# A change to a kernel

A Trainium2 kernel in Tile for eight cores. Each change is traced through the code before it is run; then its result is given, and at the end why.

## The inputs

From the reference program:

~~~python
kernel_name = 'mk_adaln_d1_jaxref_r4_85f897'
~~~

The reference program's inputs, by name, type and shape, before any split over the cores:

~~~text
L0_attn_x: bfloat16 [1, 2048, 1024]
L0_attn_Wq: bfloat16 [1024, 1024]
L0_attn_Wk: bfloat16 [1024, 256]
L0_attn_Wv: bfloat16 [1024, 256]
L0_attn_Wo: bfloat16 [1024, 1024]
L0_ffn_route_w: bfloat16 [8, 1024]
L0_ffn_A: bfloat16 [8, 16, 1024]
L0_ffn_Bw: bfloat16 [8, 1024, 16]
L0_c: bfloat16 [1, 1024]
L0_wmod: bfloat16 [1024, 6144]
~~~

## The kernel

This version passes the check below.

~~~python
from contextlib import ExitStack
import numpy as np
import concourse.bass as bass
from concourse import mybir
F32 = mybir.dt.float32
BF = mybir.dt.bfloat16
FP16 = mybir.dt.float16
U32 = mybir.dt.uint32
ACT = mybir.ActivationFunctionType
ALU = mybir.AluOpType
AX = mybir.AxisListType
ET = mybir.EngineType
PSUM = bass.MemoryType.PSUM
GROUPS = [list(range(8))]
MESH = ("core_a", "core_b", "hbm")
SCALE = 1.0 / float(np.sqrt(32.0))
STAND = 3.3 / (0.7978845608 * 32.0)
NC = 8
CT = 256
TK = 32
def input_shard_spec():
    return {
        "L0_attn_Wq": (None, MESH),
        "L0_attn_Wk": (None, MESH),
        "L0_attn_Wv": (None, MESH),
    }
def _tables():
    import ml_dtypes
    bf = ml_dtypes.bfloat16
    inv = (1.0 / 500000.0 ** (np.arange(0, 32, 2, dtype=np.float32) / 32)).astype(np.float32)
    fr = np.outer(np.arange(2048, dtype=np.float32), inv).astype(np.float32)
    c, s = np.cos(fr), np.sin(fr)
    cc = np.concatenate([c, c], 1).reshape(16, 128, 32).transpose(1, 0, 2)
    ss = np.concatenate([s, s], 1).reshape(16, 128, 32).transpose(1, 0, 2)
    rope = np.stack([cc, ss], 2).reshape(128, 16 * 2 * 32).astype(np.float16)
    eye = np.eye(128, dtype=np.float32)
    i = np.arange(128)
    pm = 0.25 * np.concatenate([i[:, None] // 4 == i[None, :] // 4, i[:, None] % 32 == i[None, :] % 32], 1)
    pm = np.ascontiguousarray(pm).astype(np.float32)
    iota = np.tile(np.arange(8, dtype=np.float32), (128, 1))
    f32c = np.ascontiguousarray(np.concatenate([eye, iota], 1)).astype(np.float32)
    km = np.where(i[None, :] < i[:, None], -1e30, 0.0)
    bfc = np.concatenate([km, eye, km.T], 1).astype(bf)
    return dict(rope=rope, pm=pm, f32c=f32c, bfc=bfc, eyeh=eye.astype(np.float16))
def kernel(tc, ins, outs):
    nc = tc.nc
    tb = {k: nc.inline_tensor(v, name="k_" + k) for k, v in _tables().items()}
    with ExitStack() as st:
        _body(tc, nc, ins, outs[0], tb, st)
def _after(tc, inst, dep):
    tc.add_manual_dep(inst.ins, dep.ins.name, mybir.DependencyInfo(
        mybir.DependencyClass.Sync, mybir.DependencyReason.DATA), reason="order")
def _body(tc, nc, ins, out, tb, st):
    x = ins["L0_attn_x"]
    cst = st.enter_context(tc.sbuf_pool(name="cst", bufs=1))
    big = st.enter_context(tc.sbuf_pool(name="big", bufs=1))
    wk = st.enter_context(tc.sbuf_pool(name="wk", bufs=3))
    ppool = st.enter_context(tc.sbuf_pool(name="pp", bufs=6))
    ps_s = st.enter_context(tc.tile_pool(name="ps_s", bufs=2, space=PSUM))
    ps_v = st.enter_context(tc.tile_pool(name="ps_v", bufs=1, space=PSUM))
    ps_m = st.enter_context(tc.tile_pool(name="ps_m", bufs=3, space=PSUM))
    def mm(shape, dt, name):
        return ps_m.tile(shape, dt, tag="mm", name=name)
    hold = [0]
    def take():
        while hold[0] >= 2:
            yield -1
        hold[0] += 1
    def free():
        hold[0] -= 1
    startup = ExitStack()
    startup.enter_context(tc.manual_schedule(engines={ET.PE, ET.Activation, ET.DVE, ET.Pool, ET.SP}))
    nc.scalar.preload_act_table_set("natural_log_exp_and_others")
    pid = nc.sync.partition_id()
    cb_ = cst.tile([128, 8], BF, name="c_in")
    nc.scalar.dma_start(out=cb_[:], in_=ins["L0_c"][0, :].rearrange("(p k) -> p k", k=8))
    pmt = cst.tile([128, 2, 128], F32, name="pmt")
    nc.scalar.dma_start(out=pmt[:].rearrange("p a b -> p (a b)"), in_=tb["pm"][:, :])
    idh = cst.tile([128, 128], FP16, name="idh")
    nc.scalar.dma_start(out=idh[:], in_=tb["eyeh"][:, :])
    wm = big.tile([128, 6, 8, 128], BF, name="wm")
    wmv = ins["L0_wmod"].rearrange("(p k) (m c) -> p k m c", k=8, m=6)
    def load_wm(m):
        return nc.sync.dma_start(out=wm[:, m], in_=wmv[:, :, m, bass.ds(pid * 128, 128)])
    xo = big.tile([128, NC, 256], BF, name="xo")
    xv = x[0].rearrange("(c s) (h d) -> h s c d", c=NC, h=4)
    xa = big.tile([128, NC, 256], BF, name="xa")
    xav = x[0].rearrange("(c r t) (h f) -> r (t h) c f", c=NC, r=8, h=4)
    def load_xa(a, b):
        return nc.sync.dma_start(out=xa[:, a:b, :], in_=xav[bass.ds(pid, 1), :, a:b, :].rearrange("o p c f -> (o p) c f"))
    load_xa(0, 1)
    load_wm(1)
    load_wm(0)
    wqkv = big.tile([128, 8, 192], BF, name="wqkv")
    nc.sync.dma_start(out=wqkv[:, :, 0:128], in_=ins["L0_attn_Wq"].rearrange("(k p) n -> p k n", p=128))
    nc.sync.dma_start(out=wqkv[:, :, 128:160], in_=ins["L0_attn_Wk"].rearrange("(k p) n -> p k n", p=128))
    nc.sync.dma_start(out=wqkv[:, :, 160:192], in_=ins["L0_attn_Wv"].rearrange("(k p) n -> p k n", p=128))
    rope = cst.tile([128, 16, 2, 32], FP16, name="rope")
    nc.sync.dma_start(out=rope[:].rearrange("p t a d -> p (t a d)"), in_=tb["rope"][:, :])
    fc = cst.tile([128, 136], F32, name="fc")
    bfc = cst.tile([128, 384], BF, name="bfc")
    nc.sync.dma_start(out=bfc[:], in_=tb["bfc"][:, :])
    def late0(dep):
        _after(tc, load_xa(1, 4), dep)
        _after(tc, nc.sync.dma_start(out=fc[:], in_=tb["f32c"][:, :]), dep)
        _after(tc, load_xa(4, 8), dep)
    eyef, iota8 = fc[:, 0:128], fc[:, 128:136]
    kmask, idb, qmask = bfc[:, 0:128], bfc[:, 128:256], bfc[:, 256:384]
    wo = big.tile([128, 8, 1024], BF, name="wo")
    an = big.tile([128, 1024], BF, name="an")
    rn = big.tile([8, 1024], BF, name="rn")
    bwn = big.tile([128, 8, 8, 16], BF, name="bwn")
    def late1(dep):
        for m in (2, 4, 3, 5):
            _after(tc, load_wm(m), dep)
        _after(tc, nc.sync.dma_start(out=an[:], in_=ins["L0_ffn_A"].rearrange("e r d -> (e r) d")), dep)
        _after(tc, nc.sync.dma_start(out=rn[:], in_=ins["L0_ffn_route_w"][:, :]), dep)
    def late2(dep):
        for h in range(4):
            _after(tc, nc.sync.dma_start(out=xo[32 * h:32 * h + 32, :, :], in_=xv[h, bass.ds(pid * TK, TK), :, :]), dep)
        wov = ins["L0_attn_Wo"].rearrange("(k p) n -> p k n", p=128)
        bwv = ins["L0_ffn_Bw"].rearrange("e (j p) r -> p e j r", p=128)
        for k in range(8):
            _after(tc, nc.sync.dma_start(out=bwn[:, k], in_=bwv[:, k]), dep)
        for k in range(8):
            _after(tc, nc.sync.dma_start(out=wo[:, k], in_=wov[:, k]), dep)
    q4s = [big.tile([128, 2, 4, 64], FP16, name=f"q4_{c}") for c in range(NC)]
    k4s = [big.tile([128, 2, 2, 64], FP16, name=f"k4_{c}") for c in range(NC)]
    V = big.tile([128, 16, 33], BF, name="V")
    ones = cst.tile([128, 128], F32, name="ones")
    onesh = cst.tile([128, 128], FP16, name="onesh")
    half = cst.tile([128, 2], F32, name="half")
    Lst = cst.tile([128, NC, 8], F32, name="Lst")
    nc.gpsimd.memset(half[:, 0:1], -0.5)
    nc.gpsimd.memset(half[:, 1:2], 0.5)
    nc.gpsimd.memset(onesh[:], 0.0)
    nc.gpsimd.memset(onesh[0:1, :], 1.0)
    wb = cst.tile([128, 192], FP16, name="wb")
    nc.gpsimd.memset(wb[:], 0.0)
    ab = cst.tile([128, 144], FP16, name="ab")
    nc.gpsimd.memset(ab[:], 0.0)
    nc.gpsimd.memset(V[:, :, 32:33], 1.0)
    nc.gpsimd.memset(ones[:], 1.0)
    def init_qk(c):
        nc.gpsimd.memset(q4s[c][:, :, :, 32:64], 0.0)
        nc.gpsimd.memset(k4s[c][:, :, :, 32:33], 1.0)
        nc.gpsimd.memset(k4s[c][:, :, :, 33:64], 0.0)
    kT2 = big.tile([128, 2, 2048], FP16, name="kT2")
    nc.vector.memset(kT2[64:128, 0, :], 0.0)
    nc.vector.memset(kT2[0:64, 1, :], 0.0)
    for c in range(NC):
        init_qk(c)
    scs = cst.tile([128, 8, 3], BF, name="scs")
    def silu_c():
        cf = cst.tile([128, 8], F32, name="cf")
        nc.vector.tensor_copy(cf[:], cb_[:])
        ce = cst.tile([128, 8], F32, name="ce")
        nc.scalar.activation(ce[:], cf[:], ACT.Exp, scale=-1.0)
        yield
        nc.vector.tensor_scalar(ce[:], ce[:], 1.0, None, op0=ALU.add)
        nc.vector.reciprocal(ce[:], ce[:])
        nc.vector.tensor_tensor(cf[:], cf[:], ce[:], op=ALU.mult)
        res = cst.tile([128, 8], F32, name="res")
        nc.vector.tensor_copy(scs[:, :, 0], cf[:])
        nc.vector.tensor_tensor(res[:], cf[:], scs[:, :, 0], op=ALU.subtract)
        yield
        nc.vector.tensor_copy(scs[:, :, 1], res[:])
        nc.vector.tensor_tensor(res[:], res[:], scs[:, :, 1], op=ALU.subtract)
        nc.vector.tensor_copy(scs[:, :, 2], res[:])
        yield
    def mods(ms, tag, out_m):
        n = len(ms)
        pm = mm([128, n, 3], F32, "pm" + tag)
        for i, m in enumerate(ms):
            for k in range(8):
                nc.tensor.matmul(pm[:, i, :], lhsT=wm[:, m, k, :], rhs=scs[:, k, :],
                                 start=(k == 0), stop=(k == 7))
        if tag == "a":
            yield
        mod1 = cst.tile([128, n], F32, name="mod1" + tag)
        red = nc.vector.tensor_reduce(mod1[:], pm[:], axis=AX.X, op=ALU.add)
        if tag == "a":
            late0(red)
        mod = cst.tile([128, 8, n], F32, name="mod" + tag)
        with tc.collective(replica_groups=GROUPS, shared_outs=[mod[:]], sems=1, stream="m" + tag) as cc:
            (recv,) = cc.sems
            inc = cc.remote_dma_broadcast_einops(mod[:], mod1[:], remote_sem=recv, repeat="R p f -> S p R f")
            cc.wait_inc(recv, inc, acquire=[mod[:]])
        out_m.update({m: mod[:, :, i] for i, m in enumerate(ms)})
        yield 0
    def ln_stats(srcs, tag, w):
        n = len(srcs)
        st6 = wk.tile([128, n, 6], F32, tag="st6" + tag, name="st6" + tag)
        mv = wk.tile([128, 2, n], F32, tag="mv" + tag, name="mv" + tag)
        for i, src in enumerate(srcs):
            nc.vector.bn_stats(st6[:, i, :], src)
            nc.vector.bn_aggr(mv[:, :, i], st6[:, i, :])
        return mv
    def ln_mean(mv, tag, w):
        n = mv.shape[2]
        pl = mm([128, 2, n], F32, "pl")
        nc.tensor.matmul(pl[:].rearrange("p a n -> p (a n)"), lhsT=pmt[:, w, :], rhs=mv[:].rearrange("p a n -> p (a n)"),
                         start=True, stop=True)
        ms = wk.tile([128, 2, n], F32, tag="ms" + tag, name="ms" + tag)
        nc.vector.tensor_copy(ms[:], pl[:])
        d = wk.tile([128, n], F32, tag="d" + tag, name="d" + tag)
        nc.vector.tensor_tensor(d[:], mv[:, 0, :], ms[:, 0, :], op=ALU.subtract)
        nc.vector.tensor_tensor(d[:], d[:], d[:], op=ALU.mult)
        return ms, d
    def ln_rstd(ms, d, tag, w):
        n = d.shape[1]
        pl2 = mm([128, n], F32, "pl2")
        nc.tensor.matmul(pl2[:], lhsT=pmt[:, w, :], rhs=d[:], start=True, stop=True)
        rs = wk.tile([128, n], F32, tag="rs" + tag, name="rs" + tag)
        nc.vector.scalar_tensor_tensor(rs[:], pl2[:], 1e-5, ms[:, 1, :], op0=ALU.add, op1=ALU.add)
        nc.gpsimd.tensor_tensor(rs[:], rs[:], half[:, 0:1].to_broadcast([128, n]), op=ALU.pow)
        return rs
    def xhat(src, ms, rs, i, tag, eng=None):
        xh = wk.tile([128, 256], FP16, tag="xh" + tag, name="xh" + tag, bufs=8 if tag == "1" else 2)
        (eng or nc.vector).tensor_scalar(xh[:], src, ms[:, 0, i:i + 1], rs[:, i:i + 1], op0=ALU.subtract, op1=ALU.mult)
        return xh
    def xh_transposed(xh, dst, order, act=False):
        pt = mm([128, 2, 128], FP16, "pth")
        for k in range(2):
            nc.tensor.transpose(pt[:, k, :], xh[:, k * 128:(k + 1) * 128], idh[:])
        (nc.scalar.copy if act else nc.vector.tensor_copy)(dst.rearrange("p (h k) t -> p k h t", h=4),
                              pt[:].rearrange("p k (%s) -> p k h t" % order, h=4))
    gathered = set()
    hTg = [big.tile([128, 8, 8, TK], FP16, name=f"hTg{c}") for c in range(NC)]
    hown = [big.tile([128, 8, TK], FP16, name=f"hown{c}") for c in range(NC)]
    def send_h(c):
        g = hTg[c]
        with tc.collective(replica_groups=GROUPS, shared_outs=[g[:]], sems=1, stream=f"h{c % 2}") as cc:
            (recv,) = cc.sems
            inc = cc.remote_dma_broadcast_einops(g[:], hown[c][:], remote_sem=recv, repeat="R p k t -> S p k R t")
            cc.wait_inc(recv, inc, acquire=[g[:]])
        gathered.add(c)
    def ln1(cs, send=True):
        n = len(cs)
        t = "n%d" % n
        st6 = wk.tile([128, n, 6], F32, tag="st6" + t, name="st6" + t)
        mv = wk.tile([128, 2, n], F32, tag="mv" + t, name="mv" + t)
        for i, c in enumerate(cs):
            nc.vector.bn_stats(st6[:, i, :], xa[:, c, :])
            nc.vector.bn_aggr(mv[:, :, i], st6[:, i, :])
            yield 1
        ms, d = ln_mean(mv, t, 0)
        yield 2
        rs = ln_rstd(ms, d, t, 0)
        yield 2
        if cs[0] == 4:
            nb = wk.tile([128, n], F32, tag="nb", name="nb")
            nc.vector.scalar_tensor_tensor(nb[:], ms[:, 0, :], -1.0, rs[:], op0=ALU.mult, op1=ALU.mult)
            xhs = []
            for i, c in enumerate(cs):
                xh = wk.tile([128, 256], FP16, tag="xh1", name="xh1", bufs=8)
                nc.scalar.activation(xh[:], xa[:, c, :], ACT.Identity, scale=rs[:, i:i + 1], bias=nb[:, i:i + 1])
                xhs.append(xh)
                yield 1
        else:
            xhs = [xhat(xa[:, c, :], ms, rs, i, "1") for i, c in enumerate(cs)]
        yield 2
        for i, c in enumerate(cs):
            xh_transposed(xhs[i], hown[c][:], "t h", cs[0] == 4)
            if send:
                send_h(c)
            yield 1
    P = {}
    M2 = {}
    def prep_post():
        def gate(raw, name):
            sg = cst.tile([128, 8], F32, name=name + "_s")
            nc.vector.tensor_scalar(sg[:], raw, 0.0, 2.0, op0=ALU.is_ge, op1=ALU.mult)
            mg = cst.tile([128, 8], F32, name=name + "_m")
            nc.vector.tensor_scalar(mg[:], raw, -1.0, None, op0=ALU.mult)
            nc.vector.tensor_tensor(mg[:], mg[:], raw, op=ALU.max)
            nc.vector.tensor_scalar(mg[:], mg[:], 0.25, None, op0=ALU.max)
            nc.vector.tensor_scalar(sg[:], sg[:], -1.0, None, op0=ALU.add)
            nc.vector.tensor_tensor(mg[:], mg[:], sg[:], op=ALU.mult)
            return mg
        arr = big.tile([128, 8, 136], BF, name="arr")
        pa = mm([128, 8, 128], BF, "pa")
        for k in range(8):
            nc.tensor.transpose(pa[:, k, :], an[:, k * 128:(k + 1) * 128], idb)
        nc.scalar.copy(arr[:, :, 0:128], pa[:])
        yield 1
        pr = mm([128, 8, 8], BF, "pr")
        for k in range(8):
            nc.tensor.transpose(pr[:, k, :], rn[:, k * 128:(k + 1) * 128], idb[0:8, 0:8])
        nc.vector.tensor_copy(arr[:, :, 128:136], pr[:])
        yield 2
        ga = gate(M2[2], "ga")
        gab = big.tile([128, 256], F32, name="gab")
        yield from take()
        pg = mm([128, 256], F32, "pg")
        for h in range(4):
            dg = wk.tile([128, 2, 128], F32, tag="dg", name="dg")
            for k in range(2):
                nc.scalar.activation(dg[:, k, :], eyef, ACT.Copy, scale=ga[:, h * 2 + k:h * 2 + k + 1])
            yield 2
            nc.tensor.matmul(pg[32 * h:32 * h + 32, :], lhsT=ones[:, 0:32], rhs=dg[:].rearrange("p a b -> p (a b)"),
                             start=True, stop=True, tile_position=(0, 32 * h), skip_group_check=True)
        nc.vector.tensor_copy(gab[:], pg[:])
        free()
        yield 1
        cb1 = cst.tile([128, 8], F32, name="cb1")
        nc.vector.tensor_scalar(cb1[:], M2[4], 1.0, None, op0=ALU.add)
        sbh = cst.tile([128, 8], FP16, name="sbh")
        nc.vector.tensor_copy(sbh[:], M2[3])
        ar = big.tile([128, 8, 144], FP16, name="ar")
        rf = wk.tile([128, 8, 8], F32, tag="rf", name="rf")
        nc.vector.tensor_tensor(rf[:], arr[:, :, 128:136], cb1[:].unsqueeze(2).to_broadcast([128, 8, 8]), op=ALU.mult)
        nc.vector.tensor_copy(ar[:, :, 128:136], rf[:])
        nc.vector.tensor_tensor(ar[:, :, 136:144], rf[:], ar[:, :, 128:136], op=ALU.subtract)
        for k in range(8):
            if k % 2:
                nc.scalar.activation(ar[:, k, 0:128], arr[:, k, 0:128], ACT.Copy, scale=cb1[:, k:k + 1])
            else:
                nc.vector.tensor_scalar(ar[:, k, 0:128], arr[:, k, 0:128], cb1[:, k:k + 1], None, op0=ALU.mult)
            if k % 2 == 1:
                yield 1
        yield 1
        pb_ = mm([1, 136], F32, "pbias")
        for k in range(8):
            nc.tensor.matmul(pb_[:], lhsT=sbh[:, k:k + 1], rhs=arr[:, k, :], start=(k == 0), stop=(k == 7))
        abf = cst.tile([1, 136], F32, name="abf")
        nc.vector.tensor_copy(abf[:], pb_[:])
        nc.vector.tensor_copy(ab[0:1, 0:136], abf[:])
        nc.vector.tensor_tensor(ab[0:1, 136:144], abf[:, 128:136], ab[0:1, 128:136], op=ALU.subtract)
        yield 1
        gb = gate(M2[5], "gb")
        bwr = big.tile([128, 8, 8, 16], BF, name="bwr")
        for j in range(8):
            nc.vector.tensor_scalar(bwr[:, j], bwn[:, :, j, :], gb[:, j:j + 1], None, op0=ALU.mult)
            if j % 2 == 1:
                yield 1
        yield 2
        pb = mm([128, 8, 128], BF, "pb")
        for j in range(8):
            nc.tensor.transpose(pb[:, j, :], bwr[:, j].rearrange("p e r -> p (e r)"), idb)
        bwg = big.tile([128, 1024], BF, name="bwg")
        nc.vector.tensor_copy(bwg[:], pb[:].rearrange("p a b -> p (a b)"))
        P.update(gab=gab, ar=ar, ab=ab, bwg=bwg)
        yield 1
    qT = big.tile([128, 2, 2048], FP16, name="qT")
    wf = big.tile([128, 8, 192], FP16, name="wf")
    kap = cst.tile([128, 1], F32, name="kap")
    def fold_wqkv(M):
        ca1 = cst.tile([128, 8], F32, name="ca1")
        nc.vector.tensor_scalar(ca1[:], M[1], 1.0, None, op0=ALU.add)
        sah = cst.tile([128, 8], FP16, name="sah")
        nc.vector.tensor_copy(sah[:], M[0])
        stand_scale()
        for k in (5, 7, 6, 4, 3, 2, 1, 0):
            if k % 3 == 2:
                nc.scalar.activation(wf[:, k, :], wqkv[:, k, :], ACT.Copy, scale=ca1[:, k:k + 1])
            else:
                nc.vector.tensor_scalar(wf[:, k, :], wqkv[:, k, :], ca1[:, k:k + 1], None, op0=ALU.mult)
        yield
        pb = mm([1, 192], F32, "pbq")
        for k in range(8):
            nc.tensor.matmul(pb[:], lhsT=sah[:, k:k + 1], rhs=wqkv[:, k, :], start=(k == 0), stop=(k == 7))
        nc.vector.tensor_copy(wb[0:1, :], pb[:])
    def stand_scale():
        sq = cst.tile([128, 8, 32], F32, name="sq")
        s1 = cst.tile([128, 1], F32, name="s1")
        nc.scalar.activation(sq[:], wqkv[:, :, 128:160], ACT.Square, accum_out=s1[:])
        pk = mm([128, 1], F32, "pkap")
        nc.tensor.matmul(pk[:], lhsT=ones[:], rhs=s1[:], start=True, stop=True)
        nc.vector.tensor_copy(kap[:], pk[:])
        nc.gpsimd.tensor_tensor(kap[:], kap[:], half[:, 1:2], op=ALU.pow)
        nc.gpsimd.tensor_scalar(kap[:], kap[:], -STAND, None, op0=ALU.mult)
    def exact_block0():
        q4, k4 = q4s[0], k4s[0]
        pt = mm([128, 3, 128], FP16, "pt0")
        for p in range(2):
            nc.tensor.transpose(pt[:, p, :], q4[:, 0, 2 * p:2 * p + 2, :].rearrange("p h d -> p (h d)"), idh[:])
        nc.tensor.transpose(pt[:, 2, :], k4[:, 0].rearrange("p j d -> p (j d)"), idh[:])
        qk0 = wk.tile([128, 3, 128], FP16, tag="qk0", name="qk0")
        nc.vector.tensor_copy(qk0[:], pt[:])
        yield 1
        mx = wk.tile([128, 2, 2], F32, tag="mx", name="mx")
        pdd = [mm([128, 2, 128], F32, "s00") for j in range(2)]
        for j in range(2):
            nc.tensor.matmul(pdd[j][:], lhsT=idb, rhs=qmask.unsqueeze(1).to_broadcast([128, 2, 128]),
                             start=True, stop=False, skip_group_check=True)
        for p in range(2):
            for j in range(2):
                nc.tensor.matmul(pdd[j][:, p, :], lhsT=qk0[64 * j:64 * j + 32, p, :],
                                 rhs=qk0[64 * j:64 * j + 32, 2, :], start=False, stop=True,
                                 tile_position=(64 * j, 0), skip_group_check=True)
        yield 1
        for j in range(2):
            nc.vector.tensor_reduce(mx[:, :, j], pdd[j][:], axis=AX.X, op=ALU.max)
        nc.vector.tensor_scalar(q4[:, 0, :, 32], mx[:].rearrange("p a j -> p (a j)"), -1.0, None, op0=ALU.mult)
    first_mm = {}
    def qkv(c):
        q4, k4 = q4s[c], k4s[c]
        yield from take()
        ps = mm([128, 2, 192], F32, "qkv")
        def rope_of(b0, n):
            bs = slice(b0, b0 + n)
            t0 = c * 2 + b0
            A = wk.tile([128, 2, 5, 32], FP16, tag="rA", name="rA")
            B = wk.tile([128, 2, 5, 32], FP16, tag="rB", name="rB")
            src = ps[:, bs, 0:160].rearrange("p b (h d) -> p b h d", d=32)
            nc.vector.tensor_tensor(A[:, bs], src, rope[:, t0:t0 + n, 0, :].unsqueeze(2).to_broadcast([128, n, 5, 32]), op=ALU.mult)
            nc.vector.tensor_tensor(B[:, bs], src, rope[:, t0:t0 + n, 1, :].unsqueeze(2).to_broadcast([128, n, 5, 32]), op=ALU.mult)
            nc.vector.tensor_tensor(q4[:, bs, :, 0:16], A[:, bs, 0:4, 0:16], B[:, bs, 0:4, 16:32], op=ALU.subtract)
            nc.vector.tensor_tensor(q4[:, bs, :, 16:32], A[:, bs, 0:4, 16:32], B[:, bs, 0:4, 0:16], op=ALU.add)
            def kb(t, lo):
                return t[:, bs, 4:5, lo:lo + 16].to_broadcast([128, n, 2, 16])
            nc.vector.tensor_tensor(k4[:, bs, :, 0:16], kb(A, 0), kb(B, 16), op=ALU.subtract)
            nc.vector.tensor_tensor(k4[:, bs, :, 16:32], kb(A, 16), kb(B, 0), op=ALU.add)
            (nc.scalar.copy if c < 4 else nc.vector.tensor_copy)(V[:, t0:t0 + n, 0:32], ps[:, bs, 160:192])
        def stand_of(b0, n):
            l1 = wk.tile([128, 2, 4], F32, tag="l1", name="l1")
            nc.vector.tensor_reduce(l1[:, b0:b0 + n], q4[:, b0:b0 + n, :, 0:32], axis=AX.X, op=ALU.add,
                                    apply_absolute_value=True)
            nc.vector.tensor_scalar(q4[:, b0:b0 + n, :, 32], l1[:, b0:b0 + n], kap[:, 0:1], None, op0=ALU.mult)
        for b in range(2):
            for k in range(8):
                i = nc.tensor.matmul(ps[:, b, :],
                                     lhsT=hTg[c][:, k, 4 * b:4 * b + 4, :].rearrange("p r t -> p (r t)"),
                                     rhs=wf[:, k, :], start=(k == 0), stop=False)
                if c not in first_mm:
                    first_mm[c] = i
                if k % 2 == 1 and k < 7:
                    yield 1
            nc.tensor.matmul(ps[:, b, :], lhsT=onesh[:], rhs=wb[:], start=False, stop=True)
            if c == 0:
                rope_of(b, 1)
                if b == 1:
                    stand_of(1, 1)
                    free()
                    yield 2
                    yield from exact_block0()
                    hold[0] += 1
            elif b == 1:
                rope_of(0, 2)
                stand_of(0, 2)
            if b == 1:
                free()
            yield 1
        yield 4
        pq = mm([128, 3, 256], FP16, "pq")
        for b in range(2):
            for p in range(2):
                nc.tensor.transpose(pq[:, p, b * 128:(b + 1) * 128],
                                    q4[:, b, 2 * p:2 * p + 2, :].rearrange("p h d -> p (h d)"), idh[:])
            nc.tensor.transpose(pq[:, 2, b * 128:(b + 1) * 128], k4[:, b].rearrange("p j d -> p (j d)"), idh[:])
        nc.vector.tensor_copy(kT2[0:64, 0, c * CT:(c + 1) * CT], pq[0:64, 2, :])
        nc.vector.tensor_copy(kT2[64:128, 1, c * CT:(c + 1) * CT], pq[64:128, 2, :])
        (nc.scalar.copy if c < 4 else nc.vector.tensor_copy)(qT[:, :, c * CT:(c + 1) * CT], pq[:, 0:2, :])
        yield 1
    ctx = {}
    cgs = {}
    def emit_S(stp):
        c, kb = stp["k"]
        off = max(0, kb - 2 * c) * 128
        s = ps_s.tile([128, 2, 2, CT], F32, tag="s", name="s")
        diag = kb >= 2 * c
        for j in range(2):
            if diag:
                nc.tensor.matmul(s[:, j, :, off:off + 128], lhsT=idb, rhs=kmask.unsqueeze(1).to_broadcast([128, 2, 128]),
                                 start=True, stop=False, skip_group_check=True)
            nc.tensor.matmul(s[:, j, :, off:], lhsT=kT2[:, j, kb * 128:(kb + 1) * 128],
                             rhs=qT[:, :, c * CT + off:(c + 1) * CT],
                             start=not diag, stop=True, skip_group_check=True)
        Pt = ppool.tile([128, 2, 2, CT], BF, tag="P", name="P")
        nc.scalar.activation(Pt[:, :, :, off:], s[:, :, :, off:], ACT.Exp, scale=SCALE)
        stp["P"] = Pt
    def emit_PV(stp):
        c, kb = stp["k"]
        if kb == 0:
            ctx[c] = ps_v.tile([128, 2, 2, 2, 33], F32, tag="pv", name="pv")
        pv = ctx[c]
        Pt = stp["P"]
        for j in range(2):
            for p in range(2):
                for b in range(max(0, kb - 2 * c), 2):
                    nc.tensor.matmul(pv[:, j, p, b, :], lhsT=Pt[:, j, p, b * 128:(b + 1) * 128], rhs=V[:, kb, :],
                                     start=(kb == 0 and j == 0 and b == 0 and p == 0), stop=(kb == 2 * c + b),
                                     skip_group_check=True)
        if kb < 2 * c + 1:
            return
        ctxn = wk.tile([128, 2, 2, 2, 32], BF, tag="ctxn", name="ctxn")
        L = Lst[:, c, :].rearrange("p (j q b) -> p j q b", j=2, q=2)
        nc.vector.tensor_copy(L, pv[:, :, :, :, 32])
        rc = wk.tile([128, 2, 2, 2], F32, tag="rc", name="rc")
        nc.vector.reciprocal(rc[:], L)
        for j in range(2):
            nc.vector.tensor_tensor(ctxn[:, :, :, j, :].rearrange("t b p d -> t p b d"), pv[:, j, :, :, 0:32],
                                    rc[:, j].unsqueeze(3).to_broadcast([128, 2, 2, 32]), op=ALU.mult)
        ctx[c] = ctxn
    def send_ctx(c):
        ctxn = ctx[c]
        pc = mm([128, CT], BF, "pc")
        for b in range(2):
            nc.tensor.transpose(pc[:, b * 128:(b + 1) * 128], ctxn[:, b].rearrange("p a b d -> p (a b d)"), idb)
        ctxT = wk.tile([128, 8, TK], BF, tag="ctxT", name="ctxT")
        nc.vector.tensor_copy(ctxT[:].rearrange("p s t -> p (s t)"), pc[:])
        cg = big.tile([128, 8, TK], BF, name=f"cg{c}")
        with tc.collective(replica_groups=GROUPS, shared_outs=[cg[:]], sems=1, stream=f"a{c % 2}") as cc:
            (recv,) = cc.sems
            inc = cc.remote_dma_broadcast_einops(cg[:], ctxT[:], remote_sem=recv, rearrange="R p S t -> S p R t")
            cc.wait_inc(recv, inc, acquire=[cg[:]])
        cgs[c] = cg
    def post(c):
        cg = cgs[c]
        gab, ar, ab, bwg = P["gab"], P["ar"], P["ab"], P["bwg"]
        yield from take()
        w = mm([128, 256], F32, "w")
        for r in range(8):
            for n in range(4):
                nc.tensor.matmul(w[32 * n:32 * n + 32, :], lhsT=cg[:, r, :], rhs=wo[:, r, n * 256:(n + 1) * 256],
                                 start=(r == 0), stop=(r == 7), tile_position=(0, 32 * n), skip_group_check=True)
            if r == 3:
                yield 1
        x1 = wk.tile([128, 256], F32, tag="x1", name="x1")
        nc.vector.tensor_tensor(x1[:], w[:], gab[:], op=ALU.mult)
        free()
        (nc.vector if c == NC - 1 else nc.gpsimd).tensor_tensor(x1[:], x1[:], xo[:, c, :], op=ALU.add)
        mv = ln_stats([x1[:]], "2", 1)
        yield 3
        ms, d = ln_mean(mv, "2", 1)
        yield 2
        rs = ln_rstd(ms, d, "2", 1)
        xh = xhat(x1[:], ms, rs, 0, "2")
        yield 3
        h2 = wk.tile([128, 8, TK], FP16, tag="h2", name="h2")
        xh_transposed(xh, h2[:], "h t")
        yield 2
        pr = mm([TK, 144], F32, "pr2")
        for k in range(8):
            nc.tensor.matmul(pr[:], lhsT=h2[:, k, :], rhs=ar[:, k, :], start=(k == 0), stop=False)
        nc.tensor.matmul(pr[:], lhsT=onesh[:, 0:TK], rhs=ab[:], start=False, stop=True)
        lg = wk.tile([TK, 16], F32, tag="lg", name="lg")
        nc.vector.tensor_copy(lg[:, 8:16], pr[:, 136:144])
        nc.vector.tensor_tensor(lg[:, 0:8], pr[:, 128:136], lg[:, 8:16], op=ALU.add)
        m8 = wk.tile([TK, 8], F32, tag="m8", name="m8")
        nc.vector.max(m8[:], lg[:, 0:8])
        i8 = wk.tile([TK, 8], U32, tag="i8", name="i8")
        nc.vector.max_index(i8[:], m8[:], lg[:, 0:8])
        ix = wk.tile([TK, 1], F32, tag="ix", name="ix")
        nc.vector.tensor_copy(ix[:], i8[:, 0:1])
        rw = wk.tile([TK, 8], F32, tag="rw", name="rw")
        nc.vector.tensor_scalar(rw[:], iota8[0:TK], ix[:, 0:1], m8[:, 0:1], op0=ALU.is_equal, op1=ALU.mult)
        wh = wk.tile([TK, 8, 16], BF, tag="wh", name="wh")
        nc.vector.tensor_tensor(wh[:], pr[:, 0:128].rearrange("p (e r) -> p e r", r=16),
                                rw[:].unsqueeze(2).to_broadcast([TK, 8, 16]), op=ALU.mult)
        yield 4
        pw = mm([128, TK], BF, "pw")
        nc.tensor.transpose(pw[:], wh[:].rearrange("p e r -> p (e r)"), idb[0:TK, 0:TK])
        whT = wk.tile([128, TK], BF, tag="whT", name="whT")
        nc.vector.tensor_copy(whT[:], pw[:])
        yield 2
        po = mm([128, 256], F32, "po")
        for n in range(4):
            nc.tensor.matmul(po[32 * n:32 * n + 32, :], lhsT=whT[:], rhs=bwg[:, n * 256:(n + 1) * 256],
                             start=True, stop=True, tile_position=(0, 32 * n), skip_group_check=True)
        x2 = wk.tile([128, 256], BF, tag="x2", name="x2")
        nc.vector.tensor_tensor(x2[:], po[:], x1[:], op=ALU.add)
        og = big.tile([128, 8, 256], BF, name=f"og{c % 4}", tag=f"og{c % 4}")
        with tc.collective(replica_groups=GROUPS, shared_outs=[og[:]], sems=1, stream=f"o{c % 2}") as cc:
            (recv,) = cc.sems
            inc = cc.remote_dma_broadcast_einops(og[:], x2[:], remote_sem=recv, repeat="R p f -> S p R f")
            cc.wait_inc(recv, inc, acquire=[og[:]])
        for h in range(4):
            eng = nc.scalar if (c == NC - 1 and h % 2) else nc.sync
            eng.dma_start(out=out[0, c * CT:(c + 1) * CT, h * 256:(h + 1) * 256].rearrange("(r t) d -> t r d", t=TK),
                          in_=og[32 * h:32 * h + 32])
        yield 1
    def run(*gens):
        for g in gens:
            for _ in g:
                pass
    l0 = ln1([0], send=False)
    l1 = ln1([1, 2, 3], send=False)
    sc = silu_c()
    M1 = {}
    mg = mods((0, 1), "a", M1)
    next(l0)
    next(sc)
    next(l0)
    next(sc)
    next(l0)
    next(sc)
    next(l0)
    next(mg)
    next(mg)
    run(l0)
    send_h(0)
    run(fold_wqkv(M1))
    junk = ps_v.tile([128, 512], F32, tag="pv", name="junk")
    for _ in range(4):
        nc.tensor.matmul(junk[:, 0:384], lhsT=idh[:], rhs=wqkv[:, 0:2, :].rearrange("p a b -> p (a b)"),
                         start=True, stop=True)
    next(l1)
    next(l1)
    next(l1)
    q0 = qkv(0)
    for n in range(40):
        if next(q0, None) is None:
            break
        if n in (3, 5, 7, 8, 9, 10):
            next(l1)
        if n in (8, 9, 10):
            send_h(n - 7)
    run(l1)
    startup.close()
    tc.no_sync_barrier()
    steps = [dict(k=(c, kb)) for c in range(NC) for kb in range(2 * c + 2)]
    tasks = [("l4", lambda: ln1([4, 5, 6, 7])), ("q1", lambda: qkv(1)), ("mb", lambda: mods((2, 4, 3, 5), "b", M2)),
             ("q2", lambda: qkv(2)), ("q3", lambda: qkv(3)), ("q4", lambda: qkv(4)), ("pp", prep_post),
             ("q5", lambda: qkv(5)), ("p0", lambda: post(0)),
             ("p1", lambda: post(1)), ("q6", lambda: qkv(6)), ("p2", lambda: post(2)), ("p3", lambda: post(3)),
             ("q7", lambda: qkv(7)), ("p4", lambda: post(4)), ("p5", lambda: post(5)), ("p6", lambda: post(6))]
    sent = {}
    done = {"q0"}
    active = []
    LA = 2
    pe = [0.0]
    mm0 = nc.tensor.matmul
    def startable(name, i):
        if name[0] == "q":
            return int(name[1:]) in gathered
        if name[0] == "p" and name != "pp":
            return "pp" in done and sent.get(int(name[1:]), 10 ** 6) + 4 <= i
        return True
    def cost():
        return 0
    def advance(a, i):
        try:
            d = next(a[1])
            a[2] = i + abs(d)
            return d
        except StopIteration:
            active.remove(a)
            done.add(a[0])
    def fill(i, budget):
        n = 0
        while n < budget:
            k = 0
            while k < len(tasks) and len(active) < 3:
                if startable(tasks[k][0], i):
                    nm, f = tasks.pop(k)
                    active.append([nm, f(), i])
                else:
                    k += 1
                    if k > 2:
                        break
            a = next((a for a in active if a[2] <= i), None)
            if a is None:
                return
            if advance(a, i) != -1:
                n += 1
    def force(name):
        if name[0] == "q" and int(name[1:]) not in gathered:
            force("l1" if int(name[1:]) < 4 else "l4")
        while name not in done:
            a = next((a for a in active if a[0] == name), None)
            if a is None:
                k = next(k for k, t in enumerate(tasks) if t[0] == name)
                nm, f = tasks.pop(k)
                a = [nm, f(), 0]
                active.append(a)
            blocked = advance(a, 0) == -1
            for o in list(active):
                if o is not a and (blocked or o[0] == "l4"):
                    advance(o, 0)
    late1(first_mm[0])
    fill(0, 1)
    emitted = 0
    for i, s in enumerate(steps):
        c = s["k"][0]
        while emitted < min(len(steps), i + 1 + LA):
            force("q%d" % steps[emitted]["k"][0])
            if steps[emitted]["k"] == (2, 0):
                late2(first_mm[2])
            emit_S(steps[emitted])
            emitted += 1
        look = 3 if c < 2 else 7
        force("q%d" % steps[min(i + look, len(steps) - 1)]["k"][0])
        fill(i, 2)
        emit_PV(s)
        if i + 1 == len(steps) or steps[i + 1]["k"][0] != c:
            send_ctx(c)
            sent[c] = i
    active.insert(0, ["p7", post(NC - 1), 0])
    i = len(steps) + 4
    while active or tasks:
        fill(i, 1)
        for a in list(active):
            if advance(a, i) == -1:
                continue
        i += 1
~~~

## The check

Each version is built for the chip and then run in the instruction-level simulator with its race detector on. The run must end, and the outputs must be finite and agree with the reference within bounds. A version can fail by a data race, a semaphore race, a deadlock, NaN or inf, wrong values, a read of memory that it has not written, or a refusal by the build. The simulator fills memory that was never written with NaN and refuses most reads of bytes that still belong to an earlier tile. Tile gives a tile its slot at its first write; tiles of one tag take their slots in the order in which the code first writes them, while other ready work may be reordered; a deadlock over slots is found when the kernel is built.

## Change 1, to the kernel above

~~~diff
--- before.py
+++ after.py
@@ -39,8 +39,15 @@
     pm = np.ascontiguousarray(pm).astype(np.float32)
     iota = np.tile(np.arange(8, dtype=np.float32), (128, 1))
     f32c = np.ascontiguousarray(np.concatenate([eye, iota], 1)).astype(np.float32)
-    km = np.where(i[None, :] < i[:, None], -1e30, 0.0)
-    bfc = np.concatenate([km, eye, km.T], 1).astype(bf)
+    qm = np.where(i[None, :] > i[:, None], -1e30, 0.0)
+    dm = np.zeros((128, 4, 128), np.float32)
+    for j in range(2):
+        for t in range(64):
+            dm[64 * j + t, 0, t] = 1.0
+            dm[64 * j + t, 1, 64 + t] = 1.0
+            dm[64 * j + t, 2, :t] = -1e30
+            dm[64 * j + t, 3, :64 + t] = -1e30
+    bfc = np.concatenate([dm.reshape(128, 512), eye, qm], 1).astype(bf)
     return dict(rope=rope, pm=pm, f32c=f32c, bfc=bfc, eyeh=eye.astype(np.float16))
 def kernel(tc, ins, outs):
     nc = tc.nc
@@ -58,12 +65,12 @@
     ppool = st.enter_context(tc.sbuf_pool(name="pp", bufs=6))
     ps_s = st.enter_context(tc.tile_pool(name="ps_s", bufs=2, space=PSUM))
     ps_v = st.enter_context(tc.tile_pool(name="ps_v", bufs=1, space=PSUM))
-    ps_m = st.enter_context(tc.tile_pool(name="ps_m", bufs=3, space=PSUM))
+    ps_m = st.enter_context(tc.tile_pool(name="ps_m", bufs=2, space=PSUM))
     def mm(shape, dt, name):
         return ps_m.tile(shape, dt, tag="mm", name=name)
     hold = [0]
     def take():
-        while hold[0] >= 2:
+        while hold[0] >= 1:
             yield -1
         hold[0] += 1
     def free():
@@ -98,14 +105,15 @@
     rope = cst.tile([128, 16, 2, 32], FP16, name="rope")
     nc.sync.dma_start(out=rope[:].rearrange("p t a d -> p (t a d)"), in_=tb["rope"][:, :])
     fc = cst.tile([128, 136], F32, name="fc")
-    bfc = cst.tile([128, 384], BF, name="bfc")
+    bfc = cst.tile([128, 768], BF, name="bfc")
     nc.sync.dma_start(out=bfc[:], in_=tb["bfc"][:, :])
     def late0(dep):
         _after(tc, load_xa(1, 4), dep)
         _after(tc, nc.sync.dma_start(out=fc[:], in_=tb["f32c"][:, :]), dep)
         _after(tc, load_xa(4, 8), dep)
     eyef, iota8 = fc[:, 0:128], fc[:, 128:136]
-    kmask, idb, qmask = bfc[:, 0:128], bfc[:, 128:256], bfc[:, 256:384]
+    dm = bfc[:, 0:512].rearrange("p (a b) -> p a b", a=4)
+    idb, qmask = bfc[:, 512:640], bfc[:, 640:768]
     wo = big.tile([128, 8, 1024], BF, name="wo")
     an = big.tile([128, 1024], BF, name="an")
     rn = big.tile([8, 1024], BF, name="rn")
@@ -145,9 +153,7 @@
         nc.gpsimd.memset(q4s[c][:, :, :, 32:64], 0.0)
         nc.gpsimd.memset(k4s[c][:, :, :, 32:33], 1.0)
         nc.gpsimd.memset(k4s[c][:, :, :, 33:64], 0.0)
-    kT2 = big.tile([128, 2, 2048], FP16, name="kT2")
-    nc.vector.memset(kT2[64:128, 0, :], 0.0)
-    nc.vector.memset(kT2[0:64, 1, :], 0.0)
+    kT = big.tile([128, 2048], FP16, name="kT")
     for c in range(NC):
         init_qk(c)
     scs = cst.tile([128, 8, 3], BF, name="scs")
@@ -449,8 +455,7 @@
                 nc.tensor.transpose(pq[:, p, b * 128:(b + 1) * 128],
                                     q4[:, b, 2 * p:2 * p + 2, :].rearrange("p h d -> p (h d)"), idh[:])
             nc.tensor.transpose(pq[:, 2, b * 128:(b + 1) * 128], k4[:, b].rearrange("p j d -> p (j d)"), idh[:])
-        nc.vector.tensor_copy(kT2[0:64, 0, c * CT:(c + 1) * CT], pq[0:64, 2, :])
-        nc.vector.tensor_copy(kT2[64:128, 1, c * CT:(c + 1) * CT], pq[64:128, 2, :])
+        nc.vector.tensor_copy(kT[:, c * CT:(c + 1) * CT], pq[:, 2, :])
         (nc.scalar.copy if c < 4 else nc.vector.tensor_copy)(qT[:, :, c * CT:(c + 1) * CT], pq[:, 0:2, :])
         yield 1
     ctx = {}
@@ -460,35 +465,45 @@
         off = max(0, kb - 2 * c) * 128
         s = ps_s.tile([128, 2, 2, CT], F32, tag="s", name="s")
         diag = kb >= 2 * c
+        if diag:
+            for t in range(2):
+                for j in range(2):
+                    r = slice(64 * j, 64 * j + 64)
+                    nc.tensor.matmul(s[:, j, :, off:off + 128], lhsT=dm[r, t, :],
+                                     rhs=dm[r, 2 + t, :].unsqueeze(1).to_broadcast([64, 2, 128]),
+                                     start=(t == 0), stop=False, tile_position=(64 * j, 0), skip_group_check=True)
         for j in range(2):
-            if diag:
-                nc.tensor.matmul(s[:, j, :, off:off + 128], lhsT=idb, rhs=kmask.unsqueeze(1).to_broadcast([128, 2, 128]),
-                                 start=True, stop=False, skip_group_check=True)
-            nc.tensor.matmul(s[:, j, :, off:], lhsT=kT2[:, j, kb * 128:(kb + 1) * 128],
-                             rhs=qT[:, :, c * CT + off:(c + 1) * CT],
-                             start=not diag, stop=True, skip_group_check=True)
+            nc.tensor.matmul(s[:, j, :, off:], lhsT=kT[64 * j:64 * j + 33, kb * 128:(kb + 1) * 128],
+                             rhs=qT[64 * j:64 * j + 33, :, c * CT + off:(c + 1) * CT],
+                             start=not diag, stop=True, tile_position=(64 * j, 0), skip_group_check=True)
         Pt = ppool.tile([128, 2, 2, CT], BF, tag="P", name="P")
         nc.scalar.activation(Pt[:, :, :, off:], s[:, :, :, off:], ACT.Exp, scale=SCALE)
         stp["P"] = Pt
     def emit_PV(stp):
         c, kb = stp["k"]
         if kb == 0:
-            ctx[c] = ps_v.tile([128, 2, 2, 2, 33], F32, tag="pv", name="pv")
-        pv = ctx[c]
+            ctx[c] = [ps_v.tile([128, 2, 2, 2, 33], F32, tag=f"pv{t}", name=f"pv{t}") for t in range(2)]
+        pvs = ctx[c]
         Pt = stp["P"]
         for j in range(2):
             for p in range(2):
                 for b in range(max(0, kb - 2 * c), 2):
-                    nc.tensor.matmul(pv[:, j, p, b, :], lhsT=Pt[:, j, p, b * 128:(b + 1) * 128], rhs=V[:, kb, :],
-                                     start=(kb == 0 and j == 0 and b == 0 and p == 0), stop=(kb == 2 * c + b),
-                                     skip_group_check=True)
+                    for t in range(2):
+                        r = slice(64 * t, 64 * t + 64)
+                        nc.tensor.matmul(pvs[t][:, j, p, b, :], lhsT=Pt[r, j, p, b * 128:(b + 1) * 128], rhs=V[r, kb, :],
+                                         start=(kb == 0 and j == 0 and b == 0 and p == 0), stop=(kb == 2 * c + b),
+                                         tile_position=(64 * t, 0), skip_group_check=True)
         if kb < 2 * c + 1:
             return
+        pa = wk.tile([128, 2, 2, 2, 33], F32, tag="pva", name="pva")
+        nc.vector.tensor_copy(pa[:], pvs[0][:])
+        pv = wk.tile([128, 2, 2, 2, 33], F32, tag="pvs", name="pvs")
+        nc.vector.tensor_tensor(pv[:], pvs[1][:], pa[:], op=ALU.add)
         ctxn = wk.tile([128, 2, 2, 2, 32], BF, tag="ctxn", name="ctxn")
         L = Lst[:, c, :].rearrange("p (j q b) -> p j q b", j=2, q=2)
-        nc.vector.tensor_copy(L, pv[:, :, :, :, 32])
+        nc.gpsimd.tensor_copy(L, pv[:, :, :, :, 32])
         rc = wk.tile([128, 2, 2, 2], F32, tag="rc", name="rc")
-        nc.vector.reciprocal(rc[:], L)
+        nc.vector.reciprocal(rc[:], pv[:, :, :, :, 32])
         for j in range(2):
             nc.vector.tensor_tensor(ctxn[:, :, :, j, :].rearrange("t b p d -> t p b d"), pv[:, j, :, :, 0:32],
                                     rc[:, j].unsqueeze(3).to_broadcast([128, 2, 2, 32]), op=ALU.mult)
@@ -592,7 +607,7 @@
     run(l0)
     send_h(0)
     run(fold_wqkv(M1))
-    junk = ps_v.tile([128, 512], F32, tag="pv", name="junk")
+    junk = ps_v.tile([128, 512], F32, tag="pv0", name="junk")
     for _ in range(4):
         nc.tensor.matmul(junk[:, 0:384], lhsT=idh[:], rhs=wqkv[:, 0:2, :].rearrange("p a b -> p (a b)"),
                          start=True, stop=True)
~~~

### Trace

1. The hunks, in order.
 - `_tables`: `km` goes; `dm` [128,4,128] and `qm` come; `bfc` is now 512+128+128 = 768 columns.
 - Pools: `ps_m` goes from 3 slots to 2, and `take()` admits one holder instead of two.
 - The `bfc` tile becomes [128,768], with new slices `dm`, `idb` and `qmask`.
 - `kT2` [128,2,2048] and its two memsets go; `kT` [128,2048] comes.
 - `qkv`: two half copies become one copy into `kT`.
 - `emit_S`: masks are built by two K=64 matmuls per `j`; score matmuls use K=33 at row tile `64*j`.
 - `emit_PV`: tags `pv0` and `pv1`, row tiles at 0 and 64; `pva` and `pvs` are added in `wk`; the `L` copy moves to GpSimd.
 - `junk` takes tag `pv0`.

2. PSUM banks. An `s` tile holds 2·2·256·4 = 4096 bytes, two banks; two slots give 4. `pv0` and `pv1` take one bank each (2·2·2·33·4 = 1056 bytes; `junk` 2048 bytes). `ps_m` takes 2. The sum is 8 of 8 banks, so it fits.

3. Mask values. For row t of a half, `dm[.,0,:]` is one at key t and `dm[.,2,:]` is -1e30 for queries below t. The product therefore masks q < k for keys 0..63. Slices 1 and 3 do the same for key 64+t and q < 64+t. Checks: key 0 has an empty `:0`, and key 127 masks 0..126. This equals the old `km`. `qm` masks column > row, which equals the old `km.T`. All values come from the `bfc` load.

4. Do two row tiles write one bank in `emit_S`? `s[:, j]` spans 2·256·4 = 2048 bytes, so j=0 and j=1 lie in separate banks, each fed only by its own row tile. The Trainium skill's PSUM page names different row tiles in one bank as the collision; that does not occur here. On a diagonal block, t=0 carries `start`, t=1 adds, and the score matmul adds. At kb=2c, off=0, so columns 128..255 have cleared bits and are overwritten; that is right. For kb<2c the score matmul itself starts.

5. Does K=33 lose anything? `k4` columns 32 = 1 and 33:64 = 0, and `q4` column 32 is the shift with 33:64 = 0. Rows 64j..64j+32 hold all non-zero terms. The single copy writes all 128 rows of `kT` from `pq[:, 2, :]`, which the transposes fill for both b. The removed zero memsets only served the K=128 product. Closed.

6. `emit_PV`. Row tile t writes only `pvs[t]`, so each bank has one row tile. `start` comes at the first (j,p,b) of kb=0 per t, clearing the whole bank; later first writes overwrite. `Pt[r]` and `V[r]` both begin at 64t. For kb=2c+1 only b=1 is used, matching `off`=128. The sum reads `pvs[1]` from PSUM and `pa` from SBUF, one PSUM input. GpSimd reads `pv` in SBUF, not PSUM. SBUF changes by +6.2 KiB for two wk tags of three slots, +0.75 KiB for `bfc`, −4 KiB for `kT`: small.

7. Now the two `mm` slots. Which stretch holds most `mm` tiles at once? `exact_block0` has `pdd = [mm(...) for j in range(2)]`, two tiles both written before a `yield 1`, and both read only after it by `nc.vector.tensor_reduce(mx[:, :, j], pdd[j][:], ...)`. The question is whether another `mm` tile is first written in that gap.

8. Count the yields of `q0`. `take()` passes without yielding, as hold is 0.
 - b=0: n=0,1,2 after k=1,3,5; n=3 at the closing `yield 1`.
 - b=1: n=4,5,6; after ropes, `stand_of` and `free()`, n=7 at `yield 2`.
 - `exact_block0`: `pt0` and its copy, n=8; the six `pdd` matmuls, n=9; the reduces, then n=10.

9. Count `l1 = ln1([1, 2, 3], send=False)`. Three `next(l1)` before the loop do the stats. n=3 does `ln_mean`; n=5 does `ln_rstd`; n=7 the three `xhat`; n=8 the first `xh_transposed`; n=9 the second; n=10 the third. The list `(3, 5, 7, 8, 9, 10)` indeed contains 9.

10. At n=9, then, `next(l1)` runs `pt = mm([128, 2, 128], FP16, "pth")`, two PE transposes into it, and `nc.vector.tensor_copy` out of it (`act` is False since cs[0]=1). This comes after the `pdd` matmuls and before their reduces. Live `mm` tiles: `pdd[0]`, `pdd[1]`, `pth`, three in all. The old pool had exactly 3 slots; the new one has 2. The `take()` limit does not help, since neither `pdd` nor `pth` goes through it.

11. Could the reduces move ahead of the `pth` copy? This stretch lies before `startup.close()`, under `tc.manual_schedule` with PE, Activation, DVE, Pool and SP, so each of these engines keeps code order. DVE order: copy of `pth`, then the `pdd` reduces. PE order: `pdd` matmuls, then `pth` transposes. The transposes need a slot; a slot is freed once all accessors of a `pdd` tile are done, and the last accessor is a reduce. The reduce stands behind the `pth` copy on DVE, and the copy needs the transposes. The circle is closed: transposes → `pdd` release → reduce → copy → transposes.

12. Might an older tile's slot be the one reused? `ps` was last read by the n=6 to n=7 ropes and copies, `pt0` by the `qk0` copy, and the first `pth` at n=8; all are freed before, and the two `pdd` tiles occupy both slots. No third slot remains at n=9. The later main loop, with one holder and short-lived others, keeps a slot turning; it is reached only after this point.

13. Weighing. The mask, the row tiles, the banks and the sum hold. The slot cycle at n=9 is fixed by code order and occurs on every schedule that keeps the manual order. The forecast is a deadlock over the two `mm` slots, found at build time. The remaining doubt is that `manual_schedule` might allow reordering, which its printed use does not suggest.

Verdict before the run: it deadlocks (chance of passing: 6 in 100).

### Result

The version deadlocked.

~~~text
concourse.bass_interp.DeadlockException: Deadlock detected!
Tile pth_414 (needed by I-415, InstMatmult from kernel.py::231) is waiting for a slot of tag 'mm' of pool 'ps_m' (bufs=2); all of that tag's slots are held by s00_406, s00_407.
If the tiles on a line above must be live at the same time, raise bufs= for their tag or give some of them another tag.
Core 0, ins I-416, InstMatmult from kernel.py::231 deadlocked waiting for instruction I-415, InstMatmult from kernel.py::231 to start in instruction I-416
Core 0, ins I-417, InstTensorCopy from kernel.py::232 deadlocked waiting for instruction I-416, InstMatmult from kernel.py::231 to complete in instruction I-417
Core 0, ins I-417, InstTensorCopy from kernel.py::232 deadlocked waiting for instruction I-415, InstMatmult from kernel.py::231 to complete in instruction I-417
Core 0, ins I-420, InstRemoteDMABroadcastHostgenTriggerAnt from kernel.py::241 deadlocked waiting for instruction I-417, InstTensorCopy from kernel.py::232 to complete in instruction I-420
Core 0, ins I-421, InstRemoteWaitInc from kernel.py::242 deadlocked waiting for instruction I-420, InstRemoteDMABroadcastHostgenTriggerAnt from kernel.py::241 to complete in instruction I-421
Core 0, ins I-422, InstTensorReduce from kernel.py::400 deadlocked waiting for instruction I-417, InstTensorCopy from kernel.py::232 to start in instruction I-422
Core 0, ins I-423, InstTensorReduce from kernel.py::400 deadlocked waiting for instruction I-422, InstTensorReduce from kernel.py::400 to start in instruction I-423
Core 0, ins I-424, InstTensorScalarPtr from kernel.py::401 deadlocked waiting for instruction I-422, InstTensorReduce from kernel.py::400 to complete in instruction I-424
Core 0, ins I-424, InstTensorScalarPtr from kernel.py::401 deadlocked waiting for instruction I-423, InstTensorReduce from kernel.py::400 to complete in instruction I-424
Core 0, ins I-426, InstMatmult from kernels/t
~~~

## Trying a fix

Steps 10 and 11 found this fault: `pth_414` is the tile at n=9, I-415 its first transpose, `s00_406` and `s00_407` the two `pdd` tiles, I-422 the reduce behind copy I-417. `bufs=2` set it off; the pair needs space outside `ps_m`, such as the idle `ps_s`.

~~~diff
--- before.py
+++ after.py
@@ -387,16 +387,16 @@
         yield 1
         mx = wk.tile([128, 2, 2], F32, tag="mx", name="mx")
-        pdd = [mm([128, 2, 128], F32, "s00") for j in range(2)]
+        pdd = ps_s.tile([128, 2, 2, CT], F32, tag="s", name="s00")
         for j in range(2):
-            nc.tensor.matmul(pdd[j][:], lhsT=idb, rhs=qmask.unsqueeze(1).to_broadcast([128, 2, 128]),
+            nc.tensor.matmul(pdd[:, j, :, 0:128], lhsT=idb, rhs=qmask.unsqueeze(1).to_broadcast([128, 2, 128]),
                              start=True, stop=False, skip_group_check=True)
         for p in range(2):
             for j in range(2):
-                nc.tensor.matmul(pdd[j][:, p, :], lhsT=qk0[64 * j:64 * j + 32, p, :],
+                nc.tensor.matmul(pdd[:, j, p, 0:128], lhsT=qk0[64 * j:64 * j + 32, p, :],
                                  rhs=qk0[64 * j:64 * j + 32, 2, :], start=False, stop=True,
                                  tile_position=(64 * j, 0), skip_group_check=True)
         yield 1
         for j in range(2):
-            nc.vector.tensor_reduce(mx[:, :, j], pdd[j][:], axis=AX.X, op=ALU.max)
+            nc.vector.tensor_reduce(mx[:, :, j], pdd[:, j, :, 0:128], axis=AX.X, op=ALU.max)
         nc.vector.tensor_scalar(q4[:, 0, :, 32], mx[:].rearrange("p a j -> p (a j)"), -1.0, None, op0=ALU.mult)
     first_mm = {}
~~~

One `s` tile has a bank per `j`, so the row tiles stay apart and PSUM stays at 8 banks. At n=9 only `pth` needs an `mm` slot. The other startup stretches hold at most `qkv` plus `pl` or `pl2`; later, one holder and one short-lived tile fit two slots. The `s` tag is unused until `emit_S`. The remaining risk is a hidden fault in the untested row-tiled products or in SBUF space, which looks small. Chance of passing: 87 in 100.

The patched version passed the check.

The run bears out the cause: with `s00` moved to `ps_s`, two `mm` slots suffice, and the row tiles and SBUF space pass the check; the patched version was not run on a chip. The patch cures the fault for the check and keeps all of the change. It gives up little: one `s` slot stays taken until the block 0 reduces end. The printed code shows no other pair of `mm` tiles needing this. Space outside `ps_m` was one remedy, not the only one: placing the `pth` work of n=9, with its `send_h`, behind the reduces in code order would also break this circle.

## Why change 1 failed

The deciding rule is the language's release rule: a slot of a tag returns only after every accessor of its tile. Under `tc.manual_schedule(...)` DVE keeps the code order, which puts the `pdd` reduces behind the copy of `pth`, while `pth` itself waits for a slot that only those reduces can free. Before the change the third slot of `ps_m` served `pth`, so its copy could run and the reduces behind it followed.

On a chip. The build stops while the instructions are being ordered, so no program exists and nothing reaches a chip.

The trace in hindsight. The forecast of a deadlock was right. Steps 8 to 11 decided it and hold: the yield count places `pth` at n=9, and the code order closes the circle.

Step 11 took the ordering from `manual_schedule`, and step 13 kept that as a doubt; the message settles it, since the reduce waits for the `pth` copy to start. Step 12's remark that the later main loop "keeps a slot turning" was not worked out there. The patched version, still with two slots, bears it out as far as that run goes.

To carry over. When a change lowers the `bufs` of a shared tag, count the tiles of that tag live across each yield of interleaved generators. Under a manual schedule, check whether a tile's last reader sits behind work that needs another slot of the tag.
